# A change to a kernel

A Trainium2 kernel in raw Bass. Each change is traced through the code before it is run; then its result is given, and at the end why.

## The inputs

From the reference program:

~~~python
kernel_name = 'mk_macaron_d1_jaxref_r8_a09fb3'
_drawn_inputs = setup_inputs
def setup_inputs(seed: int=0):
    np.random.seed(seed)
    _w = jnp.asarray
    def _L0_attn_setup():
        import jax, jax.numpy as jnp
        import numpy as np
        HIDDEN = 256
        HEADS = 16
        HEAD_DIM = HIDDEN // HEADS
        NEG = -10000000000.0
        key = jax.random.key(seed)
        k1, k2, k3 = jax.random.split(key, 3)
        x = jax.random.normal(k1, (2, 256, HIDDEN), dtype=jnp.float32)
        w_qkv = jax.random.normal(k2, (HIDDEN, 3 * HIDDEN), dtype=jnp.float32) / np.sqrt(HIDDEN)
        w_out = jax.random.normal(k3, (HIDDEN, HIDDEN), dtype=jnp.float32) / np.sqrt(HIDDEN)
        return {'x': x, 'w_qkv': w_qkv, 'w_out': w_out}
    _L0_attn_in = _L0_attn_setup()
    def _L0_ffn_setup():
        import jax, jax.numpy as jnp
        import numpy as np
        B, S, H, E, I, TOPK = (1, 128, 256, 16, 128, 2)
        SCALE = 1.0
        key = jax.random.key(seed)
        k0, k1, k2, k3 = jax.random.split(key, 4)
        hidden_states = jax.random.normal(k0, (B, S, H), dtype=jnp.float32)
        gate_w = jax.random.normal(k1, (E, H), dtype=jnp.float32) * 0.02
        gate_up_proj = jax.random.normal(k2, (E, H, 2 * I), dtype=jnp.float32) / np.sqrt(H)
        down_proj = jax.random.normal(k3, (E, I, H), dtype=jnp.float32) / np.sqrt(I)
        return {'hidden_states': hidden_states, 'gate_w': gate_w, 'gate_up_proj': gate_up_proj, 'down_proj': down_proj}
    _L0_ffn_in = _L0_ffn_setup()
    _d = {'L0_attn_x': _L0_attn_in['x'], 'L0_attn_w_qkv': _L0_attn_in['w_qkv'], 'L0_attn_w_out': _L0_attn_in['w_out'], 'L0_ffn_gate_w': _L0_ffn_in['gate_w'], 'L0_ffn_gate_up_proj': _L0_ffn_in['gate_up_proj'], 'L0_ffn_down_proj': _L0_ffn_in['down_proj']}
    _x0 = _d['L0_attn_x']
    _d['L0_attn_x'] = jax.random.normal(jax.random.fold_in(jax.random.key(seed), 1), (16, 256, 256), dtype=_x0.dtype)
    del _x0
    return _d
def setup_inputs(seed=0):
    import zlib
    import numpy as np
    out = dict(_drawn_inputs(seed))
    spreads = {}
    factors = {}
    for name, (base, spread) in spreads.items():
        noise = np.random.default_rng([zlib.crc32(name.encode()), seed]).standard_normal(out[name].shape)
        drawn = base * np.exp(spread * noise) if base else spread * noise
        out[name] = jnp.asarray(drawn.astype(out[name].dtype))
    for name, factor in factors.items():
        out[name] = (out[name] * factor).astype(out[name].dtype)
    return out
~~~

## The kernel

This version passes the check below. Parts that the changes do not touch are left out, as marked.

~~~python
import concourse.bass as bass
from concourse import mybir
from contextlib import ExitStack
F32 = mybir.dt.float32
BF16 = mybir.dt.bfloat16
F16 = mybir.dt.float16
U32 = mybir.dt.uint32
I32 = mybir.dt.int32
ALU = mybir.AluOpType
ACT = mybir.ActivationFunctionType
AX = mybir.AxisListType
P = 128
def macaron_block(nc, x_in, w_qkv, w_out, gate_w, gate_up, down, out):
    B, S, H = x_in.shape
# ... lines 15 to 17 left out
    I = down.shape[1]
    TOPK = 2
    EW = 32
    NE_T = B * S * TOPK // P + E
# ... lines 22 to 46 left out
    PLACES = 8
# ... lines 48 to 51 left out
    BESIDE = {"tiles": 0, "slots": 1, "first slot": 2, "second slot": 3, "parts": 4, "one-hot 0": 5, "one-hot 1": 6, "one-hot 2": 7,
# ... lines 53 to 64 left out
    with ctx:
# ... lines 66 to 86 left out
        lane_h = sb("lane_h", [P, P], F16)
        tile_h = sb("tile_h", [P, NE_T], F16)
# ... lines 89 to 137 left out
        part_rep = lay(P * PLACES // 2, "p w -> p w").bitcast(F16).rearrange("p (n r) -> p n r", r=PLACES)
        tile_rep = lay(NE_T * PLACES // 2, "p w -> p w").bitcast(F16).rearrange("p (n r) -> p n r", r=PLACES)
# ... lines 140 to 144 left out
        is_part = [lay(P * PLACES // 2, "p w -> p w").bitcast(F16).rearrange("p (n r) -> p n r", r=PLACES) for i in range(2)]
        is_tile = [lay(NE_T * PLACES // 2, "p w -> p w").bitcast(F16).rearrange("p (n r) -> p n r", r=PLACES) for i in range(2)]
# ... lines 147 to 160 left out
        ROWS = SLOTS * D
        parts = sb("parts", [P, 2, 3, 2 * S], BF16)
        left = sb("left", [P, 2, 2 * S])
# ... lines 164 to 167 left out
        TWO_ONES = 1.0 + 127.0 / 2 ** 16
        kT_words = [(shared[:, (2 + i) * half:(3 + i) * half] if i < 2 else spare[:, half:2 * half])[ROWS // 32 * 32:P, :]
# ... lines 170 to 195 left out
        woutT = left[:, 0, :]
# ... lines 197 to 207 left out
        flat_parts = parts[:, :, :, :].rearrange("p a b c -> p (a b c)").bitcast(F32)
        row_places = [gathered_rows[:, t % RING, :, :] for t in range(CUT[1])]
        row_places += [rows_in(flat_parts), rows_in(flat_parts[:, TOPK * W:]), rows_in(left[:, :, :].rearrange("p a n -> p (a n)")),
# ... lines 211 to 251 left out
        first_names = ("ln_step", "var_ready", "rstd_ready", "shift_ready", "xn_ready", "last_ready", "xn_transposed", "xnT_ready", "logitsT_done",
                       "logitsT_ready", "logits_done", "prob_ready", "picks_ready", "counts_done", "passed_ready",
                       "passed_transposed", "eid_ready", "rep_ready", "match_ready", "onehot_ready", "source_done", "source_ready", "xe_transposed",
# ... lines 255 to 259 left out
        at = {n: sem(f"{n}_at") for n in (
            "ones_set", "wqk_ready", "moment_ready", "var_ready", "rstd_ready", "deviation_ready", "mixed", "gathered0", "gathered1",
            "gathered2", "gathered3", "an_ready", "an_transposed", "anT_ready", "qk_done", "hi_ready", "left_ready",
            "mid_ready", "low_ready", "stacked_q", "stacked_k", "v_done", "v_ready", "score_done", "max_ready",
# ... lines 264 to 268 left out
        att_consts = sem("att_consts")
# ... lines 270 to 310 left out
        FETCH, MIX, MOMENTS, ROOT, NORM, Q, K, V = "fetch", "mix", "moments", "root", "norm", "q", "k", "v"
        HI_Q, HI_K, LEFT_Q, LEFT_K = "hi q", "hi k", "left q", "left k"
        MID_Q, MID_K, LOW_Q, LOW_K = "mid q", "mid k", "low q", "low k"
# ... lines 314 to 316 left out
        PE_TURN = [(-1, SCORE, 3), (-2, PASSED, 0), (-2, T, 5), (-2, T, 6), (-1, SCORE, 4), (-2, PV, 0), (-1, SCORE, 5),
                   (-2, T, 7), (-2, T, 8), (-1, SCORE, 6), (-2, T, 9), (0, COUNT, 0), (-2, COUNT, 1), (-1, SCORE, 7), (-2, PV, 1),
                   (-2, T, 10), (-2, T, 11), (-1, SCORE, 8), (-1, SCORE, 9), (-2, PV, 2), (0, V, 0), (-2, PV, 3),
                   (-1, SCORE, 10), (1, NORM, 0), (-1, SCORE, 11), (-2, UN, 0), (-2, UN, 1), (1, Q, 0), (-1, MAX, 0), (-2, TR, 0), (1, K, 0),
                   (1, GATE, 0), (-2, TR, 1), (-2, PR, 0), (-2, PR, 1), (0, SCORE, 0), (-1, T, 0), (0, SCORE, 1), (-1, T, 1),
                   (-1, T, 2), (-1, T, 3), (0, SCORE, 2), (-1, T, 4)]
        ACT_TURN = [(12, MID_Q, 0), (12, HI_K, 0), (10, T, 0), (10, T, 1), (10, T, 2), (10, T, 3), (10, ROW_L, 1), (10, T, 4),
                    (10, T, 5), (10, T, 6), (10, PV, 0), (10, T, 7), (10, T, 8), (10, ROW_L, 2), (10, PV, 1), (10, T, 9),
                    (9, ODDS, 0), (10, T, 10), (12, CC, 0), (10, T, 11), (10, PV, 2), (12, MID_K, 0), (10, PV, 3), (12, V, 0), (13, NORM, 0),
                    (10, ROW_L, 3), (11, MAX, 0), (13, HI_Q, 0), (10, TR, 0), (10, TR, 1), (13, GATE, 0), (10, ROW_L, 4)]
        DVE_TURN = [(16, ROUTE, 0), (17, SCORE, 7), (20, MIX, 0), (17, SCORE, 8), (16, ROUTE, 1), (17, SCORE, 9), (18, LOW_K, 0), (20, MOMENTS, 0),
                    (16, ROUTE, 2), (17, SCORE, 10), (16, ROUTE, 3), (17, SCORE, 11), (16, UN, 0), (17, MAX, 0), (16, UN, 1), (16, ROUTE, 4), (20, NORM, 0),
                    (19, LEFT_Q, 0), (16, PR, 0), (16, PR, 1), (18, SCORE, 0), (16, STATS, 0), (18, SCORE, 1), (16, AGG, 0), (18, SCORE, 2),
                    (16, ROUTE, 5), (18, SCORE, 3), (19, LEFT_K, 0), (16, ROUTE, 6), (18, SCORE, 4), (16, ROUTE, 7), (18, SCORE, 5), (19, LOW_Q, 0),
# ... lines 331 to 335 left out
        SP_TURN = [(0, HI_Q, 0), (0, MID_Q, 0), (0, LOW_Q, 0), (0, HI_K, 0), (0, MID_K, 0), (0, LOW_K, 0), (-1, MAX, 0)]
# ... lines 337 to 342 left out
        OF = {Q: 0, HI_Q: 0, LEFT_Q: 0, MID_Q: 0, LOW_Q: 0, K: 1, HI_K: 1, LEFT_K: 1, MID_K: 1, LOW_K: 1}
        SLOT_OF = {HI_Q: (0, 3, 4), MID_Q: (1, 5), LOW_Q: (2, 6), HI_K: (0, 5, 6), MID_K: (1, 3), LOW_K: (2, 4)}
        def after(eng, s, n):
            if n > 0:
                eng.wait_ge(s, n)
# ... lines 348 to 375 left out
        def write_ids(t):
            return nc.gpsimd.tensor_copy(row_places[t][:, :, H:H + 1].bitcast(U32), ids[:, t, :].unsqueeze(2)).then_inc(l["ids_ready"], 1)
# ... lines 378 to 434 left out
        def attn_sync(sp):
            def part(kind, n, b):
# ... lines 437 to 444 left out
                else:
                    x = OF[kind]
                    ready = {HI_Q: "hi_ready", HI_K: "hi_ready", MID_Q: "mid_ready", MID_K: "mid_ready"}
                    i = {HI_Q: 0, HI_K: 0, MID_Q: 1, MID_K: 1, LOW_Q: 2, LOW_K: 2}[kind]
                    after(sp, at[ready[kind] if kind in ready else "low_ready"], 2 * b + x + 1)
                    after(sp, at["scoreT_done"], 3 * G * (b - BUFS + 1))
                    if b < BUFS:
                        after(sp, at["ones_set"], RING + 1)
                        for r in range(RING):
                            sp.wait_ge(ye_stored[r], stores(NE_T))
                    for slot_no in SLOT_OF[kind]:
                        dst = (qT, kT)[x][b % BUFS][slot_no:ROWS:SLOTS, :, :]
                        sp.dma_start(dst.rearrange("d (h e) n -> d h (e n)", e=2), parts[:, x, i, :])\
# ... lines 458 to 468 left out
        def attn_tensor(pe):
# ... lines 470 to 472 left out
            pe.wait_ge(att_consts, 4)
            def part(kind, n, b):
                if kind == NORM:
                    after(pe, at["an_ready"], 2 * b + 2)
                    after(pe, at["left_ready"], 2 * b)
# ... lines 478 to 491 left out
                elif kind == COUNT and n == 0:
                    if b == COUNTED:
                        pe.wait_ge(at["left_ready"], 2 * (b + 1))
# ... lines 495 to 503 left out
                elif kind in (Q, K):
                    x, dst = OF[kind], (bankB, bankA)[OF[kind]]
# ... lines 506 to 515 left out
                elif kind == V:
                    after(pe, at["left_ready"], 2 * b + 1)
# ... lines 518 to 588 left out
                        last = nc.tensor.transpose((bankC, bank[2])[n][:, c * P:(c + 1) * P], att[:, n, c * P:(c + 1) * P], ident[:, :])
                    last.then_inc(at["att_transposed"], 1)
                elif kind == PR:
                    after(pe, at["attT_ready"], 2 * b + n + 1)
                    for c in range(HC):
                        last = nc.tensor.matmul(bank[n][:, 0:H + E], attT[:, n, c, :], wout_sb[:, c, :], start=(c == 0), stop=(c == HC - 1))
                    last.then_inc(at["proj_done"], 1)
            batches(PE_TURN, part)
        rows_made = [0]
        def make_row(act):
            t = rows_made[0]
            rows_made[0] += 1
            act.wait_ge(l["root_ready"], t // 2 + 1)
            if RING <= t < CUT[1]:
                act.wait_ge(at[f"gathered{t % RING}"], landed_rows(t - RING))
            elif t == 0:
                act.wait_ge(at["mixed"], NT)
            elif t == CUT[1]:
                act.wait_ge(at["stacked_q"], 16 * SLOTS * B)
                act.wait_ge(at["stacked_k"], 16 * SLOTS * B)
                act.wait_ge(at["low_ready"], 2 * B)
                act.wait_ge(at["qk_done"], 2 * B)
                act.wait_ge(at["scoreT_done"], 3 * G * (B - 2))
            elif t == CUT[1] + 7:
                act.wait_ge(at["pv_done"], G * B)
            elif t == CUT[1] + 11:
                act.wait_ge(at["o_transposed"], 2 * B)
            elif t >= CUT[2]:
                act.wait_ge(at[f"gathered{t % RING}"], landed_rows(CUT[1] - RING + t % RING))
            nc.scalar.activation(row_places[t][:, :, 0:H], x_sb[:, t, :].unsqueeze(1).broadcast_to([P, TOPK, H]), ACT.Identity,
                                 scale=rstd[:, t:t + 1], bias=offset[:, t:t + 1]).then_inc(l["row_ready"], 1)
        ROWS_AT = {(SCATTER_FROM - 1, 1): 1, (SCATTER_FROM - 1, 2): 1, (SCATTER_FROM - 1, 3): 1, (SCATTER_FROM - 1, 4): 1, (SCATTER_FROM, 1): 1, (SCATTER_FROM, 2): 1, (SCATTER_FROM, 3): 2, (SCATTER_FROM, 4): 1,
                   (SCATTER_FROM + 1, 1): 1, (SCATTER_FROM + 1, 2): 1, (SCATTER_FROM + 1, 3): 2, (SCATTER_FROM + 1, 4): 1, (SCATTER_FROM + 2, 1): 1, (SCATTER_FROM + 2, 2): 1, (SCATTER_FROM + 2, 3): 4, (SCATTER_FROM + 2, 4): 3}
        def make_rows(act, n, b):
            for _ in range(ROWS_AT.get((b, n), 0)):
                make_row(act)
        def odds(act, b):
            act.wait_ge(l["root_step"], b + 1)
            for u in range(2):
# ... lines 628 to 636 stand in the diff
                        t = 2 * b + u
                        last = nc.scalar.activation(prob[:, t, :], bank[4][:, u * E:(u + 1) * E], ACT.Identity, scale=mean[:, t:t + 1])
                    last.then_inc(l["gated"], 1)
                elif kind == ODDS:
                    if b < B - 1:
                        odds(act, b)
                elif kind == CC:
                    if b == COUNTED:
                        act.wait_ge(l["counts_done"], 1)
                        nc.scalar.copy(table[0].copied, bankA[:, :]).then_inc(l["counts_ready"], 1)
                elif kind == ROW_L:
                    make_rows(act, n, b)
                elif kind == NORM:
                    after(act, at["an_transposed"], b + 1)
                    after(act, at["v_done"], b)
                    nc.scalar.copy(anT[:, :, :].rearrange("p c n -> p (c n)"), bankA[:, :]).then_inc(at["anT_ready"], 1)
                elif kind in (HI_Q, HI_K):
                    x = OF[kind]
                    after(act, at["qk_done"], 2 * b + x + 1)
# ... lines 656 to 664 stand in the diff
                    nc.scalar.copy(v_sb[b % 2][:, :, :, 0:D], bankB[:, :].rearrange("p (u h d) -> p u h d", u=2, d=D))\
                        .then_inc(at["v_ready"], 1)
                elif kind == PV:
                    after(act, at["pv_done"], G * b + n + 1)
                    nc.scalar.copy(oT[:, n, :], bankC[:, n % 2 * S:(n % 2 + 1) * S]).then_inc(at["oT_ready"], 1)
                elif kind == MAX:
                    after(act, at["nmax_transposed"], b + 1)
                    after(act, at["maxed"], 16 * b)
                    nc.scalar.copy(nmaxT[:, :], bank[3][:, :].bitcast(BF16)[0:3 * HEADS, 0:S]).then_inc(at["nmaxT_ready"], 1)
                elif kind == T:
                    kt, h0, nh = scoreT_of(n)
                    g = n // 3
                    after(act, at["scoreT_done"], 3 * G * b + n + 1)
                    if n % 3 == 0:
                        after(act, at["pv_done"], G * b + g - 1)
                    dst = pr1[g % 2][:, :, :] if kt else pr0[g % 2][:, h0 % 4:h0 % 4 + 2, :]
                    nc.scalar.activation(dst.rearrange("p h n -> p (h n)"), bank[n % 3][:, :], ACT.Exp).then_inc(at["exp_ready"], 1)
                elif kind == TR:
                    after(act, at["att_transposed"], 2 * b + n + 1)
                    nc.scalar.copy(attT[:, n, :, :].rearrange("p c n -> p (c n)"), (bankC, bank[2])[n][:, 0:H]).then_inc(at["attT_ready"], 1)
            batches(ACT_TURN, part)
        def over_e(v, ts):
            return v[:, ts].unsqueeze(2).broadcast_to([P, ts.stop - ts.start, E])
        def flat(a):
            return a[:, :, :].rearrange("p a b -> p (a b)")
        def over_t(v, a):
            return v.unsqueeze(1).broadcast_to([P, WIDE[a], E])
        shift = P.bit_length() - 1
        def route(dve, a):
            ts, wide, tb = CLASS[a], WIDE[a], table[a]
            dve.wait_ge(l["logits_ready"], CUT[a + 1] // 2)
            ranked = prob[:, ts, :]
            yield from chain(dve, nc.vector.tensor_scalar(ranked, ranked, 1.0, None, ALU.add))
            yield from chain(dve, nc.vector.reciprocal(ranked, ranked))
            for j in range(TOPK):
                yield from chain(dve, nc.vector.tensor_reduce(top[j][:, ts], ranked, AX.X, ALU.max))
                yield from chain(dve, nc.vector.tensor_tensor(tb.eq, ranked, over_e(top[j], ts), ALU.is_equal))
                yield from chain(dve, nc.vector.tensor_tensor(tb.cand, tb.eq, rev[:, :].unsqueeze(1).broadcast_to([P, wide, E]), ALU.mult))
                yield from chain(dve, nc.vector.tensor_reduce(first[:, ts], tb.cand, AX.X, ALU.max))
                yield from chain(dve, nc.vector.tensor_tensor(tb.pick[j], tb.cand, over_e(first, ts), ALU.is_equal))
# ... lines 705 to 772 left out
            yield from chain(dve, nc.vector.tensor_tensor(tb.slot_e, tb.slot_e, back.unsqueeze(2).broadcast_to([P, E, wide]), ALU.add))
            yield from chain(dve, nc.vector.tensor_tensor(tb.slot_t, tb.before.rearrange("p (t e) -> p t e", e=E),
                                                          tb.slot_e.rearrange("p e t -> p t e"), ALU.add))
            if a > 0:
                nc.vector.tensor_tensor(tb.rest, tb.slot_t, over_t(from_rest, a), ALU.subtract)
            yield from chain(dve, nc.vector.scalar_tensor_tensor(out=tb.more, in0=tb.slot_t, scalar=0.0, in1=over_t(from_mixed, a),
                                                                 op0=ALU.is_ge, op1=ALU.mult))
            if a > 0:
                nc.vector.scalar_tensor_tensor(out=tb.rest, in0=tb.rest, scalar=0.0, in1=over_t(to_rest, a), op0=ALU.is_ge, op1=ALU.mult)
            yield from chain(dve, nc.vector.tensor_tensor(tb.slot_t, tb.slot_t, over_t(at_first, a), ALU.add))
            yield from chain(dve, nc.vector.tensor_tensor(tb.slot_t, tb.slot_t, tb.more, ALU.add))
            if a > 0:
                yield from chain(dve, nc.vector.tensor_tensor(tb.slot_t, tb.slot_t, tb.rest, ALU.add))
            for j in range(TOPK):
                yield from chain(dve, nc.vector.tensor_tensor(tb.slot_of, tb.slot_t, tb.pick[j], ALU.mult))
                yield from chain(dve, nc.vector.tensor_reduce(slot_f[:, ts, j], tb.slot_of, AX.X, ALU.add))
            nc.vector.tensor_scalar(slot[:, ts, :], slot_f[:, ts, :], -1.0, float(NE_T * P - 1), ALU.mult, ALU.add).then_inc(l["slots_ready"], 1)
            known = (1, 3, 4)[a] * E
            yield from chain(dve, nc.vector.tensor_scalar(past[0:SHARED_T, 0:known], flat(end)[0:SHARED_T, 0:known], place[0:SHARED_T, :],
                                                          None, ALU.is_le))
            if a > 0:
                dve.wait_ge(l["passed_transposed"], a)
            nc.vector.tensor_reduce(passed[0:SHARED_T, :], past[0:SHARED_T, 0:known], AX.X, ALU.add).then_inc(l["passed_ready"], 1)
            if a == 1:
                nc.vector.tensor_tensor(ahead_of, upto[1], threshold, ALU.subtract)
                nc.vector.tensor_tensor(spread, begin[:, 2, :], full[1], ALU.subtract)
                nc.vector.tensor_scalar(extra, full[0], 1.0, None, ALU.add)
                yield from chain(dve, nc.vector.tensor_tensor(start, full[1], ntile[:, 2, :], ALU.add))
                yield from chain(dve, nc.vector.tensor_tensor(start, start, extra, ALU.max))
                nc.vector.scalar_tensor_tensor(out=from_rest, in0=start, scalar=float(P), in1=threshold, op0=ALU.mult, op1=ALU.subtract)
                yield from chain(dve, nc.vector.tensor_tensor(from_mixed, spread, full[0], ALU.add))
                nc.vector.scalar_tensor_tensor(out=from_mixed, in0=from_mixed, scalar=float(P), in1=mixed_at, op0=ALU.mult, op1=ALU.subtract)
                yield from chain(dve, nc.vector.tensor_tensor(spread, spread, start, ALU.add))
        def experts_of(dve, a):
            tiles = (slice(0, SURE_0), slice(SURE_0, SURE_1), slice(SURE_1, SHARED_T))[a]
            places = (slice(0, SURE_0), slice(SURE_0, SURE_1), slice(SURE_1 + E, NE_T))[a]
            dve.wait_ge(l["passed_transposed"], a + 1)
            if a == 0:
                nc.vector.tensor_scalar(eid[:, SURE_1:SURE_1 + E], rev[0:1, :], -1.0, float(E), ALU.mult, ALU.add)
            link(dve, nc.vector.tensor_copy(eid_all[:, tiles], passed_l[a][:, tiles]))
# ... lines 813 to 819 stand in the diff
            counted = [False]
            def advance(b, n):
                if not counted[0] or (b, n) >= (COUNTED - 2, 4):
                    counted[0] = next(routing[0], None) == "counts" or counted[0]
            def part(kind, n, b):
                if kind == ROUTE:
                    if ROUTE_FROM <= (b, n) and b < B - 1:
                        for _ in range(1 + n % 2):
                            advance(b, n)
                    elif b == B - 1 and n == 0:
                        for _ in routing[0]:
                            pass
                        for reached in routing[1]:
                            if reached == "counts":
                                break
                        for _ in range(BEFORE_LAST):
                            next(routing[1])
                    elif b == B - 1 and n == 4:
                        for _ in routing[1]:
                            pass
                        experts_of(dve, 0)
                elif not ((kind, b) in begun or b == 0 and kind in (MIX, MOMENTS, NORM)):
                    attn_part(dve, kind, n, b)
            batches(DVE_TURN, part)
        stats_by = {}
        def attn_part(dve, kind, n, b):
            if kind == MIX:
                half_mixed = []
                for u in range(2):
                    t = b * 2 + u
                    r = t % RING
                    after(dve, at[f"gathered{r}"], 16 * TOPK * (t // RING + 1))
                    half_mixed.append(mark(nc.vector.scalar_tensor_tensor(out=mix[:, u, :], in0=got[r][0][:, 0:H], scalar=weight[:, t, 0:1],
                                                                          in1=x_sb[:, t, :], op0=ALU.mult, op1=ALU.add)))
                for u in range(2):
                    t = b * 2 + u
                    dve.wait_ge(step, half_mixed[u])
                    nc.vector.scalar_tensor_tensor(out=x_sb[:, t, :], in0=got[t % RING][1][:, 0:H], scalar=weight[:, t, 1:2],
                                                   in1=mix[:, u, :], op0=ALU.mult, op1=ALU.add).then_inc(at["mixed"], 1)
            elif kind == MOMENTS:
# ... lines 860 to 868 left out
            elif kind == NORM:
# ... lines 870 to 875 left out
            elif kind in (LEFT_Q, LEFT_K):
                x = OF[kind]
                after(dve, at["hi_ready"], 2 * b + x + 1)
                nc.vector.tensor_tensor(left[:, x, :], (bankB, bankA)[x][:, :], parts[:, x, 0, :], ALU.subtract)\
                    .then_inc(at["left_ready"], 1)
            elif kind in (LOW_Q, LOW_K):
                x = OF[kind]
                after(dve, at["mid_ready"], 2 * b + x + 1)
                nc.vector.tensor_tensor(parts[:, x, 2, :], left[:, x, :], parts[:, x, 1, :], ALU.subtract)\
# ... lines 885 to 899 left out
            elif kind == UN:
# ... lines 901 to 903 left out
                nc.vector.tensor_tensor(att[:, n, :].rearrange("p (h d) -> p h d", d=D), o[:, :, 0:D],
                                        rsum[:, n, :].unsqueeze(2).broadcast_to([P, HEADS, D]), ALU.mult).then_inc(at["att_ready"], 1)
# ... lines 906 to 1022 left out
        def last_tensor(pe):
# ... lines 1024 to 1055 left out
            for j in range(NE_T + 1):
# ... lines 1057 to 1064 left out
                else:
                    count_class(pe, 2, bank[4])
                    pe.wait_ge(at["left_ready"], 2 * B)
# ... lines 1068 to 1070 left out
        def last_scalar(act):
# ... lines 1072 to 1076 left out
            def weights_in(j):
# ... lines 1078 to 1080 left out
                nc.scalar.copy(wgu_l[u][:, :, :], wgu_sb[:, e, :, :]).then_inc(l["weights_ready"], 1)
            def evac_in(j):
                u = j % 2
                act.wait_ge(l["xe_transposed"], j + 1)
                nc.scalar.copy(xeT[:, u, :, :].rearrange("p c n -> p (c n)"), bank[u][:, 0:H]).then_inc(l["xeT_ready"], 1)
# ... lines 1086 to 1186 left out
        @block.gpsimd
        def _(pool):
            nc.gpsimd.memset(ident[:, :], 0.0).then_inc(const_step, 1)
            nc.gpsimd.memset(tri[:, :], 1.0).then_inc(const_step, 1)
            nc.gpsimd.memset(seg[:, :, :], 1.0).then_inc(const_step, 1)
            pool.wait_ge(const_step, 3)
            nc.gpsimd.affine_select(out=ident[:, :], in_=ident[:, :], compare_op=ALU.not_equal, fill=1.0,
                                    base=0, pattern=[[-1, P]], channel_multiplier=1).then_inc(consts, 1)
            nc.gpsimd.affine_select(out=tri[:, :], in_=tri[:, :], compare_op=ALU.is_gt, fill=0.0,
                                    base=0, pattern=[[1, P]], channel_multiplier=-1).then_inc(consts, 1)
            nc.gpsimd.memset(seg[:, :, 0:1], 0.0).then_inc(consts, 1)
            nc.gpsimd.memset(ones[:, :], 1.0).then_inc(consts, 1)
            nc.gpsimd.memset(one_e[:, :], 1.0).then_inc(consts, 1)
            nc.gpsimd.iota(rev[:, :], [[-1, E]], base=E, channel_multiplier=0,
                           allow_small_or_imprecise_dtypes=True).then_inc(consts, 1)
            nc.gpsimd.iota(tile_no[:, :], [[1, NE_T]], base=0, channel_multiplier=0,
                           allow_small_or_imprecise_dtypes=True).then_inc(consts, 1)
            nc.gpsimd.iota(lane[:, :], [[1, P]], base=0, channel_multiplier=0,
                           allow_small_or_imprecise_dtypes=True).then_inc(consts, 1)
            nc.gpsimd.iota(token[:, :], [[P, NT]], base=-NT * P // 2, channel_multiplier=1,
                           allow_small_or_imprecise_dtypes=True).then_inc(consts, 1)
            nc.gpsimd.memset(minus_half[:, :], -0.5).then_inc(consts, 1)
            nc.gpsimd.iota(place[:, :], [[1, 1]], base=0, channel_multiplier=1,
                           allow_small_or_imprecise_dtypes=True).then_inc(consts, 1)
            nc.gpsimd.iota(mixed_at, [[P, E]], base=SHARED_T * P, channel_multiplier=0,
                           allow_small_or_imprecise_dtypes=True).then_inc(consts, 1)
            nc.gpsimd.iota(mixed_end, [[P, E]], base=(SHARED_T + 1) * P, channel_multiplier=0,
                           allow_small_or_imprecise_dtypes=True).then_inc(consts, 1)
            for r in range(RING):
                nc.gpsimd.iota(ye[r][:, H:W].bitcast(U32), [[0, W - H]], base=DUMP + (r - RING) * P, channel_multiplier=1).then_inc(consts, 1)
            pool.wait_ge(consts, CONSTS)
            nc.gpsimd.memset(ident_b[:, :], 0.0).then_inc(const_step, 1)
            nc.gpsimd.memset(future[:, :, :], 0.0).then_inc(const_step, 1)
            for i in range(2):
                nc.gpsimd.memset(v_sb[i][:, :, :, :], 0.0).then_inc(const_step, 1)
            pool.wait_ge(const_step, 7)
            nc.gpsimd.affine_select(out=ident_b[:, :], in_=ident_b[:, :], compare_op=ALU.not_equal, fill=1.0,
                                    base=0, pattern=[[-1, P]], channel_multiplier=1).then_inc(att_consts, 1)
            nc.gpsimd.affine_select(out=future[:, :, :], in_=future[:, :, :], compare_op=ALU.is_ge, fill=NEG,
# ... lines 1226 to 1231 stand in the diff
        def first_tensor(pe):
            s = first_block
            def route_transposes(k):
                for r in range(RING):
                    if r < mine:
                        pe.wait_ge(s["xn_ready"], k * mine + r + 1)
                    else:
                        pe.wait_ge(s["last_ready"], k + 1)
                    if k > 1 and r % 2 == 0:
                        pe.wait_ge(s["xnT_ready"], (k - 2) * 2 + r // 2 + 1)
                    for c in range(HC):
                        last = nc.tensor.transpose(bank[k % 2 * 2 + r // 2][:, r % 2 * H + c * P:r % 2 * H + (c + 1) * P],
                                                   rows[:, k % BACK, r, c * P:(c + 1) * P], ident[:, :])
                    last.then_inc(s["xn_transposed"], 1)
            def route_logits(i, k):
                pe.wait_ge(s["xnT_ready"], (k + 1) * 2)
                later(pe, s["logitsT_ready"], k, 1, 0)
                for c in range(HC):
                    for r in range(RING):
                        last = nc.tensor.matmul(bank[4][r * EW:(r + 1) * EW, 0:P], gwT[:, c, :], xnT[:, i, r, c, :],
                                                start=(c == 0), stop=(c == HC - 1), skip_group_check=True)
                last.then_inc(s["logitsT_done"], 1)
            for k in range(ROUNDS + 1):
                if k < ROUNDS:
                    route_transposes(k)
                if k > 0:
                    q = k - 1
                    route_logits(q % 2, q)
                if k > 1 or k == ROUNDS:
                    for q in ([k - 2] if k < ROUNDS else [k - 2, k - 1]):
                        pe.wait_ge(s["logitsT_ready"], q + 1)
                        nc.tensor.transpose(bank[5 + q // 4][:, q % 4 * P:(q % 4 + 1) * P], logitsT[:, q % 2, :], ident[:, :])\
                            .then_inc(s["logits_done"], 1)
            def count(a):
                pe.wait_ge(s["picks_ready"], a + 1)
                ts, cols = slice(a * EARLY, (a + 1) * EARLY), slice(a * EARLY * E, (a + 1) * EARLY * E)
                nc.tensor.matmul(before_in[a][:, cols], tri[:, :], picks[:, ts, :].rearrange("p t e -> p (t e)"), start=True, stop=True)
                nc.tensor.matmul(bank[4][:, cols].rearrange("p (e t) -> p e t", e=E), ones[:, :],
                                 picks[:, ts, :].rearrange("p t e -> p e t"), start=True, stop=True).then_inc(s["counts_done"], 1)
            turns = EARLY * TOPK // PLACES
            def place_tokens(k):
# ... lines 1273 to 1275 left out
                for r in range(PLACES):
                    done = nc.tensor.matmul(source_in[a][:, 0:n], is_part[i][:, :, r], is_tile[i][:, 0:n, r],
                                            start=k % turns == 0 and r == 0, stop=(k + 1) % turns == 0 and r == PLACES - 1,
# ... lines 1279 to 1367 left out
        def first_scalar(act):
            s = first_block
            def route_copies(k, i):
                for r in range(0, RING, 2):
                    act.wait_ge(s["xn_transposed"], k * RING + r + 2)
                    later(act, s["logitsT_done"], k, 1, -1)
                    nc.scalar.copy(xnT[:, i, r:r + 2, :, :].rearrange("p r c n -> p (r c n)"), bank[i * 2 + r // 2][:, :])\
                        .then_inc(s["xnT_ready"], 1)
            def logits_copy(k, i):
                act.wait_ge(s["logitsT_done"], k + 1)
                later(act, s["logits_done"], k, 1, -1)
                nc.scalar.copy(logitsT[:, i, :], bank[4][:, 0:P]).then_inc(s["logitsT_ready"], 1)
# ... lines 1380 to 1384 left out
                t = k * RING + RING - 1
                nc.scalar.activation(rows[:, k % BACK, RING - 1, :], x_sb[:, t, :], ACT.Identity, scale=rstd[:, t:t + 1],
                                     bias=offset[:, t:t + 1]).then_inc(s["last_ready"], 1)
            def probabilities(h):
                act.wait_ge(s["logits_done"], (h + 1) * ROUNDS // 2)
                nc.scalar.activation(prob[:, h * NT // 2:(h + 1) * NT // 2, :],
                                     bank[5 + h][:, :].rearrange("p (t w) -> p t w", w=EW)[:, :, 0:E], ACT.Sigmoid)\
                    .then_inc(s["prob_ready"], 1)
            nc.scalar.preload_act_table(ACT.Sigmoid)
            normalise_last(0)
            for k in range(NT // RING):
                if k + 1 < ROUNDS:
                    normalise_last(k + 1)
                if k == ROUNDS - 2:
                    probabilities(0)
                route_copies(k, k % 2)
                if k:
                    logits_copy(k - 1, (k - 1) % 2)
            logits_copy(NT // RING - 1, (NT // RING - 1) % 2)
            probabilities(1)
            def evac_in(u, j):
                act.wait_ge(s["xe_transposed"], j + 1)
                nc.scalar.copy(xeT[:, u, :, :].rearrange("p c n -> p (c n)"), bank[u][:, 0:H]).then_inc(s["xeT_ready"], 1)
            def silu_gate(u, j):
                act.wait_ge(s["gu_done"], j + 1)
                nc.scalar.activation(silu[:, u, :], bank[2 + u][:, 0:I], ACT.Silu).then_inc(s["silu_ready"], 1)
            expert = [act.alloc_register(f"weight{r}_f") for r in range(2)]
            def read_expert(j, r):
                act.reg_load(expert[r], eid[0:1, bass.ds(j, 1)])
            def weights_in(u, j):
                later(act, s["gu_done"], j, 1, -1)
                e = act.snap(expert[u], min_val=0, max_val=E - 1)
                nc.scalar.copy(wgu_tile[u][:, :, :], wgu_sb[:, e, :, :]).then_inc(s["weights_ready"], 1)
            def expert_step(k, r):
                j = k * RING + r
                if exists(j + 1):
                    evac_in((r + 1) % 2, j + 1)
                silu_gate(r % 2, j)
                if exists(j + 2):
# ... lines 1424 to 1437 stand in the diff
            nc.scalar.copy(wout_sb[:, :, H:H + E], bank[6][:, 0:HC * E].rearrange("p (c e) -> p c e", e=E)).then_inc(gate_ready, 1)
            nc.scalar.preload_act_table(ACT.Silu)
            act.wait_ge(s["eid_ready"], 1)
            act.wait_ge(wgu_loaded, 16 * HC * (E // 4))
            for j in range(2):
                read_expert(j, j)
                weights_in(j, j)
            read_expert(2, 0)
            evac_in(0, 0)
            rounds = SURE // RING
            with act.Fori(0, rounds - 1) as k:
                for r in range(RING):
                    expert_step(k, r)
            expert_step(rounds - 1, 0)
            act.wait_ge(s["eid_ready"], 2)
            for r in range(1, RING):
                expert_step(rounds - 1, r)
            with act.Fori(rounds, NK - 1) as k:
                for r in range(RING):
                    expert_step(k, r)
            for r in range(RING):
                expert_step(NK - 1, r)
        @block.scalar
        def _(act):
            act.dma_start(gw_sb, gate_w).then_inc(gw_loaded, 16)
            first_scalar(act)
            attn_scalar(act)
            last_scalar(act)
        def row_stats(t):
            return nc.vector.bn_stats(stats[:, t, :], x_sb[:, t, :])
        def layernorm_moments(dve, s, ts, n):
            nc.vector.tensor_tensor(msum[:, ts], stats[:, ts, 1], stats[:, ts, 4], ALU.add)
            nc.vector.tensor_tensor(mdif[:, ts], stats[:, ts, 1], stats[:, ts, 4], ALU.subtract)
            nc.vector.tensor_tensor(vsum[:, ts], stats[:, ts, 2], stats[:, ts, 5], ALU.add).then_inc(s["ln_step"], 1)
            dve.wait_ge(s["ln_step"], n * 3 + 1)
            nc.vector.tensor_scalar(mean[:, ts], msum[:, ts], 0.5, None, ALU.mult)
            nc.vector.scalar_tensor_tensor(out=mdif[:, ts], in0=mdif[:, ts], scalar=0.25, in1=mdif[:, ts],
                                           op0=ALU.mult, op1=ALU.mult).then_inc(s["ln_step"], 1)
            dve.wait_ge(s["ln_step"], n * 3 + 2)
# ... lines 1477 to 1483 left out
        def first_vector(dve):
# ... lines 1485 to 1536 left out
            def choose(h):
# ... lines 1538 to 1540 left out
                for j in range(TOPK):
                    link(dve, nc.vector.tensor_reduce(top[j][:, ts], src[:, ts, :], AX.X, ALU.max))
                    link(dve, nc.vector.tensor_tensor(eq[:, ts, :], src[:, ts, :], over_e(top[j], ts), ALU.is_equal))
                    link(dve, nc.vector.tensor_tensor(cand[:, ts, :], eq[:, ts, :],
                                                      rev[:, :].unsqueeze(1).broadcast_to([P, EARLY, E]), ALU.mult))
# ... lines 1546 to 1583 left out
            def slots_of(a):
# ... lines 1585 to 1595 left out
                link(dve, nc.vector.tensor_tensor(slot_e[a][:, :, :], slot_e[a][:, :, :],
                                                  ahead[:, :, a].unsqueeze(2).broadcast_to([P, E, EARLY]), ALU.subtract))
# ... lines 1598 to 1601 left out
                link(dve, nc.vector.scalar_tensor_tensor(out=beyond[:, ts, :], in0=slot_t[:, ts, :], scalar=0.0,
                                                         in1=jump[:, a, :].unsqueeze(1).broadcast_to([P, EARLY, E]),
                                                         op0=ALU.is_ge, op1=ALU.mult))
                link(dve, nc.vector.tensor_tensor(slot_t[:, ts, :], slot_t[:, ts, :],
                                                  base[:, a, :].unsqueeze(1).broadcast_to([P, EARLY, E]), ALU.add))
# ... lines 1607 to 1613 left out
                if a:
                    beside("parts")
# ... lines 1616 to 1620 left out
            turns = EARLY * TOPK // PLACES
            def one_hots(k):
                i, n = k % 2, (DONE, NE_T)[k // turns]
                rs = slice(k * PLACES, (k + 1) * PLACES)
                if k > 1:
                    dve.wait_ge(s["source_done"], k - 1)
                nc.vector.tensor_tensor(is_tile[i][:, 0:n, :], tile_rep[:, 0:n, :],
                                        tile_of[:, rs].unsqueeze(1).broadcast_to([P, n, PLACES]), ALU.is_equal)\
                    .then_inc(s["match_ready"], 1)
                nc.vector.tensor_tensor(is_part[i][:, :, :], part_rep[:, :, :],
                                        part_of[:, rs].unsqueeze(1).broadcast_to([P, P, PLACES]), ALU.is_equal)\
                    .then_inc(s["match_ready"], 1)
                dve.wait_ge(s["match_ready"], 2 * k + 2)
                nc.vector.tensor_tensor(is_tile[i][:, 0:n, :], is_tile[i][:, 0:n, :],
                                        flat(token_h)[:, rs].unsqueeze(1).broadcast_to([P, n, PLACES]), ALU.mult)\
# ... lines 1636 to 1641 left out
            dve.wait_ge(s["rep_ready"], 2)
# ... lines 1643 to 1653 left out
            one_hots(turns + 1)
            experts_of(1)
            beside("one-hot 1")
            one_hots(turns + 2)
            beside("one-hot 2")
            one_hots(turns + 3)
            beside("one-hot 3")
            dve.wait_ge(s["source_done"], 2 * turns)
            nc.vector.tensor_tensor(source[:, SURE:DONE], source_in[1][:, SURE:DONE], found[:, :], ALU.add).then_inc(s["source_ready"], 1)
            nc.vector.tensor_scalar(source[:, DONE:NE_T], source_in[1][:, DONE:NE_T], middle, None, ALU.add).then_inc(s["source_ready"], 1)
            beside("rows")
            def expert_round(k, rs):
                for r in rs:
                    j = k * RING + r
                    if exists(j):
                        gated(r % 2, j)
                    if exists(j - 1):
                        evac_out((r - 1) % RING, j - 1, k - 1 if r < 1 else k)
            rounds = SURE // RING
            for j in range(TAKEN, SURE):
                expert_round(j // RING, range(j % RING, j % RING + 1))
                if j >= SURE - RING:
                    q = j - (SURE - RING)
                    dve.wait_ge(s["source_ready"], 3)
                    nc.vector.memset(kT_words[q // 2][:, q % 2 * half // 2:(q % 2 + 1) * half // 2], TWO_ONES).then_inc(at["ones_set"], 1)
            with dve.Fori(rounds, NK - 1) as k:
                expert_round(k, range(RING))
            expert_round(NK - 1, range(1))
            attn_part(dve, MIX, 0, 0)
            expert_round(NK - 1, range(1, 2))
            attn_part(dve, MOMENTS, 0, 0)
            expert_round(NK - 1, range(2, RING))
            attn_part(dve, NORM, 0, 0)
            expert_round(NK - 1, range(RING, RING + 1))
        @block.vector
        def _(dve):
            dve.wait_ge(gw_loaded, 16)
            link(dve, nc.vector.tensor_reduce(gw_mean, gw_sb, AX.X, ALU.add))
            link(dve, nc.vector.tensor_scalar(gw_mean, gw_mean, -1.0 / H, None, ALU.mult))
# ... lines 1693 to 1699 stand in the diff
            nc.vector.tensor_copy(tile_h[:, :], tile_no[:, :]).then_inc(halves_ready, 1)
            nc.vector.tensor_copy(token_h[:, :, :], token[:, :].unsqueeze(2).broadcast_to([P, NT, TOPK])).then_inc(halves_ready, 1)
            nc.vector.tensor_copy(gwT_centred, bank[7][:, HC * E:2 * HC * E].rearrange("p (c e) -> p c e", e=E))
            nc.vector.tensor_copy(gwT[:, :, 0:E], bank[7][:, 0:HC * E].rearrange("p (c e) -> p c e", e=E)).then_inc(gate_ready, 1)
            dve.wait_ge(consts, CONSTS)
            first_vector(dve)
            attn_vector(dve)
            last_vector(dve)
_INS = ["L0_attn_x", "L0_attn_w_qkv", "L0_attn_w_out", "L0_ffn_gate_w", "L0_ffn_gate_up_proj", "L0_ffn_down_proj"]
def kernel(**inputs):
    import numpy as _np
    import concourse.bacc as _bacc
    from concourse.bass_utils import run_bass_kernel_spmd as _run
    nc = _bacc.Bacc("TRN2", target_bir_lowering=False, num_devices=1)
    arrays, args = {}, []
    for name in _INS:
        a = _np.ascontiguousarray(inputs[name])
        arrays[f"in_{name}_dram"] = a
        args.append(nc.dram_tensor(f"in_{name}_dram", a.shape, mybir.dt.from_np(a.dtype), kind="ExternalInput").ap())
    shape = arrays["in_L0_attn_x_dram"].shape
    args.append(nc.dram_tensor("out_0_dram", shape, F32, kind="ExternalOutput").ap())
    macaron_block(nc, *args)
    r = _run(nc, [arrays], core_ids=[0])
    return r.results[0]["out_0_dram"]
~~~

## The check

Each version is built for the chip and then run in the instruction-level simulator with its race detector on. The run must end, and the outputs must be finite and agree with the reference within bounds. A version can fail by a data race, a semaphore race, a deadlock, NaN or inf, wrong values, a read of memory that it has not written, or a refusal by the build. The simulator fills memory that was never written with NaN and refuses most reads of bytes that still belong to an earlier tile.

## Change 1, to the kernel above

~~~diff
--- before.py
+++ after.py
@@ -628,9 +628,15 @@
                 t = 2 * b + u
                 last = nc.scalar.activation(prob[:, t, :], prob[:, t, :], ACT.Exp, scale=rstd[:, t:t + 1])
             last.then_inc(l["logits_ready"], 1)
+        def middle_of(act, kind, b):
+            x = OF[kind]
+            after(act, at["left_ready"], 2 * b + x + 1)
+            nc.scalar.copy(parts[:, x, 1, :], left[:, x, :]).then_inc(at["mid_ready"], 1)
         def attn_scalar(act):
             def part(kind, n, b):
                 if kind == GATE:
+                    if b == 0:
+                        middle_of(act, MID_Q, 0)
                     act.wait_ge(at["deviation_ready"], b + 1)
                     act.wait_ge(l["gate_done"], b + 1)
                     for u in range(2):
@@ -656,9 +662,8 @@
                     after(act, at[("stacked_q", "stacked_k")[x]], 16 * SLOTS * b)
                     nc.scalar.copy(parts[:, x, 0, :], (bankB, bankA)[x][:, :]).then_inc(at["hi_ready"], 1)
                 elif kind in (MID_Q, MID_K):
-                    x = OF[kind]
-                    after(act, at["left_ready"], 2 * b + x + 1)
-                    nc.scalar.copy(parts[:, x, 1, :], left[:, x, :]).then_inc(at["mid_ready"], 1)
+                    if (kind, b) != (MID_Q, 0):
+                        middle_of(act, kind, b)
                 elif kind == V:
                     after(act, at["v_done"], b + 1)
                     after(act, at["pv_done"], G * (b - 1))
@@ -813,7 +818,7 @@
             nc.vector.tensor_scalar(eid[:, places], eid_all[:, tiles], E - 1, None, ALU.bitwise_and).then_inc(l["eid_ready"], 1)
         ROUTE_FROM, BEFORE_LAST = (CUT[1] // 2, 5), 23
         def attn_vector(dve):
-            begun = ((LEFT_Q, 0), (MIX, 1), (LEFT_K, 0), (MOMENTS, 1), (LOW_Q, 0), (LOW_K, 0), (NORM, 1))
+            begun = ((LEFT_Q, 0), (LOW_Q, 0), (MIX, 1), (LEFT_K, 0), (LOW_K, 0), (MOMENTS, 1), (NORM, 1))
             for kind, b in begun:
                 attn_part(dve, kind, 0, b)
             routing = [route(dve, a) for a in range(2)]
@@ -1226,6 +1231,9 @@
                                     base=0, pattern=[[0, 4], [-1, P]], channel_multiplier=1).then_inc(att_consts, 1)
             for i in range(2):
                 nc.gpsimd.memset(v_sb[i][:, :, :, D:D + 1], 1.0).then_inc(att_consts, 1)
+            pool.wait_ge(att_consts, 4)
+            nc.gpsimd.memset(kT_words[2], TWO_ONES).then_inc(at["ones_set"], 1)
+            pool.wait_ge(at["ones_set"], 1)
             first_pool(pool)
             attn_pool(pool)
             last_pool(pool)
@@ -1424,14 +1432,14 @@
                     weights_in(r % 2, j + 2)
                     read_expert(j + 3, (r + 1) % 2)
             act.wait_ge(halves_ready, 3)
+            nc.scalar.copy(part_rep[:, :, :], lane_h[:, :].unsqueeze(2).broadcast_to([P, P, PLACES])).then_inc(s["rep_ready"], 1)
+            nc.scalar.copy(tile_rep[:, :, :], tile_h[:, :].unsqueeze(2).broadcast_to([P, NE_T, PLACES])).then_inc(s["rep_ready"], 1)
             act.wait_ge(wqk_loaded, 16)
             for x in range(2):
                 for c in range(HC):
                     nc.scalar.activation(wqk[:, c, x, :, :].rearrange("p e (d h) -> p e d h", d=D),
                                          wqk_in[:, c, x * H:(x + 1) * H].rearrange("p (h e d) -> p e d h", e=2, d=D),
                                          ACT.Copy, scale=1.0 if x else 1.0 / float(D) ** 0.5).then_inc(at["wqk_ready"], 1)
-            nc.scalar.copy(part_rep[:, :, :], lane_h[:, :].unsqueeze(2).broadcast_to([P, P, PLACES])).then_inc(s["rep_ready"], 1)
-            nc.scalar.copy(tile_rep[:, :, :], tile_h[:, :].unsqueeze(2).broadcast_to([P, NE_T, PLACES])).then_inc(s["rep_ready"], 1)
             act.wait_ge(gate_made, 2)
             nc.scalar.copy(woutT, bank[6][:, :]).then_inc(gate_ready, 1)
             act.wait_ge(gate_made, 3)
@@ -1693,7 +1701,6 @@
             nc.vector.tensor_scalar(gw_centred, gw_sb, gw_mean, -1.0, ALU.add, ALU.mult).then_inc(gw_ready, 1)
             dve.wait_ge(gate_made, 1)
             dve.wait_ge(consts, CONSTS)
-            nc.vector.memset(kT_words[2], TWO_ONES).then_inc(at["ones_set"], 1)
             nc.vector.memset(gwT[:, :, E:EW], 0.0)
             nc.vector.memset(eid[:, NE_T:NE_T + 4], 0)
             nc.vector.tensor_copy(lane_h[:, :], lane[:, :]).then_inc(halves_ready, 1)
~~~

### Trace

1. The diff, hunk by hunk.
 - ACT: `middle_of` is factored out. For b = 0, `MID_Q` runs at the head of `GATE` (reads `left[:, 0, :]`, writes `parts[:, 0, 1, :]`, increments `mid_ready`); the old place skips `(MID_Q, 0)`.
 - DVE: `begun` becomes LEFT_Q 0, LOW_Q 0, MIX 1, LEFT_K 0, LOW_K 0, MOMENTS 1, NORM 1.
 - Pool: waits for `att_consts` 4, sets `kT_words[2]` with an increment of `ones_set`, and waits for `ones_set` 1, all before `first_pool`.
 - ACT: the `part_rep` and `tile_rep` copies move ahead of the `wqk_loaded` wait and the four `wqk` activations.
 - DVE: its memset of `kT_words[2]` is removed.

2. Where does `MID_Q` of batch 0 now stand on ACT? `ACT_TURN` has `(13, HI_Q, 0)` and then `(13, GATE, 0)`, while `(12, MID_Q, 0)` opens the next turn for the same batch. In the turn of batch 0 the list therefore reads NORM 0, HI_Q 0, MID_Q 0, GATE 0; the smaller offsets belong to negative batches. The next turn has HI_K 0, then MID_K 0. `middle_of` waits for `left_ready` 1, which LEFT_Q 0 on DVE raises after `hi_ready` 1 from HI_Q 0. HI_Q is already issued, so the wait can be met. Each kind still runs once per batch, and `mid_ready` counts Q 0, K 0, Q 1 and so on as before.

3. Does the new DVE order close a cycle? By hand:
 - LEFT_Q 0 needs `hi_ready` 1; it raises `left_ready` to 1.
 - ACT's MID_Q 0 raises `mid_ready` to 1, ahead of the `deviation_ready` and `gate_done` waits. LOW_Q 0 needs `mid_ready` 2*0+0+1 = 1, so it runs.
 - MIX 1 waits for gathers, as before.
 - LEFT_K 0 needs `hi_ready` 2, from HI_K 0, which follows GATE 0. GATE 0 needs `deviation_ready` 1 and `gate_done` 1. The old order also had MOMENTS 1 behind LEFT_K 0, so neither can depend on MOMENTS 1.
 - LOW_K 0 needs `mid_ready` 2, from MID_K 0, which needs `left_ready` 2 from LEFT_K 0.
 - MOMENTS 1 and NORM 1 follow.
 With MID_Q left in its old slot LOW_Q 0 would still come after GATE 0, so the first hunk only makes it earlier.

4. The new demand is that MOMENTS 1 waits for MID_K 0. Could something on ACT between HI_K 0 and MID_K 0 need MOMENTS 1? The entries between are T, ROW_L, PV and ODDS of offsets 9 and 10, which are batches -3 and -2 at that turn, and `(12, CC, 0)`, which acts only at `b == COUNTED`. `advance` compares with `COUNTED - 2` at or beyond the routing start, so COUNTED is not 0. V 0 and NORM 1 come after MID_K 0. The body of `batches` is left out; its skipping of negative batches is taken from the `begun` and `b` arithmetic. No cycle appears.

5. Later waits on these semaphores: PE NORM 1 needs `left_ready` 2 and `an_ready` 4, PE V 0 needs `left_ready` 1; LEFT_Q gives V 0 its 1, and LEFT_K precedes both needs of NORM 1. SP reads `low_ready` 2*b+x+1: Q 0 gives 1, K 0 gives 2, in that order still. A middle batch, b = 7, has MID_Q in its usual slot with `left_ready` 15; the last batch is the same. For b > 0 the rewrite of `parts` is protected by HI's `stacked_q`/`stacked_k` wait of `16 * SLOTS * b`, earlier on the same queue. At b = 0 no stack is outstanding.

6. Is any byte of `parts` or `left` touched too soon? MID_Q 0 writes `parts[:, 0, 1, :]` only after LEFT_Q 0, which DVE issues after all of `first_vector`, and LOW_Q 0 reads it after `mid_ready`. `woutT = left[:, 0, :]` is overwritten by LEFT_Q, which stayed first in `begun`. Nothing is exposed by the shift.

7. Pool memset: is the operand legal? With `SLOT_OF` reaching slot 6, SLOTS is 7, D is 16, ROWS is 112 and `ROWS // 32 * 32` is 96: partitions 96 to 127 of SBUF. Pool may write SBUF; the Trainium skill's PSUM page bars it from PSUM only. `TWO_ONES` is exact in fp32 (0x3F803F80), so both bf16 halves are 1.0. The tensor is viewed as before.

8. Who else touches those bytes? The old memset followed `gate_made` 1; Pool's does not. The work ahead of `gate_made` 1 on printed lines uses `gw_sb`, `gw_mean` and `gw_centred`. Their layouts are left out, but the gate has E = 16 rows, and a tile of 16 rows from partition 0 does not meet partitions 96 to 127. Anything written after the old memset could not overlap without destroying the ones. The stacking DMAs, and through them the readers, wait for `ones_set` RING+1: one from Pool, four from `q` = 0..3, five in all. The count agrees.

9. Can Pool's `wait_ge(at["ones_set"], 1)` be met by DVE instead, a semaphore race? DVE raises it only at `j >= SURE - RING`, after expert rounds that consume gathered rows; the Trainium skill's DMA page gives indirect DMAs to GPSIMD, so those gathers must be issued in `first_pool`, behind this wait. The DVE increments are thus ordered after it. `att_consts` reaches exactly 4: ident_b, future and two from v_sb, all issued by Pool already, so that wait ends.

10. Moved copies: `lane_h` and `tile_h` are guarded by `halves_ready` 3, still above them and still raised three times on DVE. `rep_ready` reaches 2 earlier. Does that free DVE to write over something ACT still reads? `one_hots` writes `is_tile` and `is_part`; the activations read `wqk_in`, whose placement is left out, as is the body of `lay`. Were `is_tile` or `is_part` laid over `wqk_in`, the old order would have been the protection. No printed line shows such an overlap, so the point stays open. `wqk_ready` still counts four, and the later `gate_made` waits are unchanged.

11. The removed DVE memset carried no wait; its neighbours write `gwT` and `eid`, which do not depend on it. `halves_ready` follows as before.

12. Forecast: dependencies in the new order close without a cycle and counts are kept. The riskiest new access is Pool's write of `kT_words[2]`, closed by SP's `after(sp, at["ones_set"], RING + 1)`. The remaining doubt is the unseen layout behind `wqk_in` and the replicated tables. A pass is expected.

Verdict before the run: it passes the check (chance of passing: 79 in 100).

### Result

The version passed the check. It also gave the right result on a Trainium2 chip.

## Why change 1 passed

A near version failed with a data race:

~~~text
RaceCondition: Serialization hazard (Pool instruction with Q7 core 0 writing SBUF partitions 96-111 then Pool instruction with Q7 core 6 writing SBUF partitions 96-111): the earlier instruction is Pool instruction #34 and engine Pool is only synchronized with Pool instructions through #33 when the current instruction issues; two Q7 cores both reading, or both writing, the same 16 SBUF partitions at the same time can corrupt data and hang the Pool engine (seen on trn2 hardware). Make the Pool engine wait for the earlier instruction's completion before it issues the current one.
Earlier instruction:
[cut]
~~~

From that version to this one:

~~~diff
--- before.py
+++ after.py
@@ -1234,4 +1234,5 @@
             pool.wait_ge(att_consts, 4)
             nc.gpsimd.memset(kT_words[2], TWO_ONES).then_inc(at["ones_set"], 1)
+            pool.wait_ge(at["ones_set"], 1)
             first_pool(pool)
             attn_pool(pool)
~~~

The fragile place is the new Pool write `nc.gpsimd.memset(kT_words[2], TWO_ONES)`. `kT_words` is cut as `[ROWS // 32 * 32:P, :]`, which is partitions 96 to 127. Pool's Q7 cores are counted from an operand's start partition, so core 0 writes 96-111 here; in an operand that starts at partition 0, core 6 writes them.

Pool issue order does not hold one core back for another. The GPSIMD skill page warns that consecutive Pool instructions are no barrier between cores; the message gives the deciding rule: two cores both writing the same 16 partitions need a completion wait between them.

Both sides have one. `pool.wait_ge(att_consts, 4)` completes the earlier constant writes. `pool.wait_ge(at["ones_set"], 1)` completes the memset before `first_pool(pool)`.

The near version lacks only the second. Its message has core 0 writing 96-111, then core 6, with Pool synchronized only through the instruction before #34. #34 is this memset: the one added line waits for its increment, and the fault is gone. The later instruction is likely in `first_pool`, which is not printed.

In the old kernel the DVE did this memset, so Pool had no such pair. The remaining risk, the earlier LOW_Q, holds because `middle_of(act, MID_Q, 0)` heads `GATE` and raises `mid_ready` to 1.

The trace in hindsight. The forecast was right, but the hazard that decides the near version was not examined. Step 9 treats the new wait only as a possible semaphore race, and step 7 tests the memset only for partitions, memory and value. Step 12 is false in "closed by SP's `after(sp, at["ones_set"], RING + 1)`": that wait holds stacking DMAs, while the write's Pool neighbours are held by `att_consts` 4 before it and `ones_set` 1 after it. The counts recompute: `ones_set` 1+4 = 5, `att_consts` 4, `mid_ready` 1 and 2, `left_ready` 15 at b = 7. Step 9's placing of the gathers is a guess about `first_pool`; steps 4, 8 and 10 lean on left-out lines. The pass settles step 10's overlap doubt and the cycle doubt of steps 3 and 4 for this run.

To carry over. When a write moves to Pool with an operand that starts above partition 0, work out which Q7 core touches each 16 partitions there and in the Pool instructions before and after. Where the cores differ, look for a Pool wait on the earlier one's completion on each side.
